# Gather loop of the message blocks on the GpSimd queue: a small scratch tile and a fill between the indirect gathers

A Trainium2 kernel in raw Bass, reviewed for correctness before it was run.

## The reference

~~~python
import numpy as np
import jax
import jax.numpy as jnp
def _softmax(x, axis=-1):
    return jax.nn.softmax(x, axis=axis)
def _gelu(x):
    return jax.nn.gelu(x, approximate=True)
def _silu(x):
    return jax.nn.silu(x)
def _sigmoid(x):
    return jax.nn.sigmoid(x)
def _layernorm(x, axis=-1, eps=1e-05):
    m = jnp.mean(x, axis=axis, keepdims=True)
    v = jnp.var(x, axis=axis, keepdims=True)
    return (x - m) / jnp.sqrt(v + eps)
def _scatter_add(tgt, idx, src, axis=0):
    return tgt.at[idx].add(src)
def _segment_sum(src, seg, n):
    return jax.ops.segment_sum(src, seg, n)
kernel_name = 'mk_gnn_resnorm_d4_gnn_r16_52db4a'
def setup_inputs(seed: int=0):
    np.random.seed(seed)
    _w = jnp.asarray
    def _rec_inputs():
        import jax
        import jax.numpy as jnp
        _gk = jax.random.key(seed)
        x = -0.000202 + 1 * jax.random.normal(jax.random.fold_in(_gk, 1), (6250, 64), jnp.float32)
        src = jax.random.randint(jax.random.fold_in(_gk, 2), (200000,), 0, 6250, jnp.int32)
        dst = jax.random.randint(jax.random.fold_in(_gk, 3), (200000,), 0, 6250, jnp.int32)
        _o = jnp.argsort(dst, stable=True)
        src = src[_o]
        dst = dst[_o]
        edge_attr_32 = 0.000189758 + 1.00013 * jax.random.normal(jax.random.fold_in(_gk, 12), (200000, 32), jnp.float32)
        edge_weight = jax.random.uniform(jax.random.fold_in(_gk, 14), (200000,), jnp.float32, 0.0, 0.999999)
        return (x, src, dst, edge_attr_32, edge_weight)
    x, src, dst, edge_attr_32, edge_weight = _rec_inputs()
    def _L0_gnn_setup():
        import jax, jax.numpy as jnp
        import numpy as np
        N, E, H, F = (6250, 62500, 4, 64)
        D_IN = 64
        def _gat_conv(x, src, dst, W, al, ar, b, act):
            z = (x @ W).reshape(N, H, F)
            el = jnp.sum(z * al, axis=-1)
            er = jnp.sum(z * ar, axis=-1)
            e = jax.nn.leaky_relu(el[src] + er[dst], 0.2)
            m = jax.ops.segment_max(e, dst, num_segments=N)
            ex = jnp.exp(e - m[dst])
            s = jax.ops.segment_sum(ex, dst, num_segments=N)
            alpha = ex / s[dst]
            msg = z[src] * alpha[..., None]
            out = jax.ops.segment_sum(msg, dst, num_segments=N) + b
            return act(out)
        key = jax.random.key(seed)
        ks = jax.random.split(key, 12)
        sc_in = 1.0 / np.sqrt(D_IN)
        sc_f = 1.0 / np.sqrt(F)
        return {'x': jax.random.normal(ks[0], (N, D_IN), jnp.float32), 'src': jax.random.randint(ks[1], (E,), 0, N, jnp.int32), 'dst': jax.random.randint(ks[2], (E,), 0, N, jnp.int32), 'W1': jax.random.normal(ks[3], (D_IN, H * F), jnp.float32) * sc_in, 'al1': jax.random.normal(ks[4], (H, F), jnp.float32) * sc_f, 'ar1': jax.random.normal(ks[5], (H, F), jnp.float32) * sc_f, 'b1': jnp.zeros((H, F), jnp.float32), 'W2': jax.random.normal(ks[6], (F, H * F), jnp.float32) * sc_f, 'al2': jax.random.normal(ks[7], (H, F), jnp.float32) * sc_f, 'ar2': jax.random.normal(ks[8], (H, F), jnp.float32) * sc_f, 'b2': jnp.zeros((H, F), jnp.float32)}
    _L0_gnn_all = _L0_gnn_setup()
    _L0_gnn_in = {k: v for k, v in _L0_gnn_all.items() if k in ('W1', 'al1', 'ar1', 'b1', 'W2', 'al2', 'ar2', 'b2')}
    del _L0_gnn_all
    def _L1_gnn_setup():
        import jax, jax.numpy as jnp
        import numpy as np
        N = 6250
        E = 100000
        D_IN = 64
        D_OUT = 64
        N_LAYERS = 3
        def gcn_conv(x, W, b, src, dst, ew):
            n = x.shape[0]
            loop = jnp.arange(n)
            src2 = jnp.concatenate([src, loop])
            dst2 = jnp.concatenate([dst, loop])
            ew2 = jnp.concatenate([ew, jnp.ones((n,), dtype=x.dtype)])
            deg = jax.ops.segment_sum(ew2, dst2, num_segments=n)
            dinv = jnp.where(deg > 0, jax.lax.rsqrt(deg), 0.0)
            norm = dinv[src2] * ew2 * dinv[dst2]
            h = x @ W
            msg = h[src2] * norm[:, None]
            out = jax.ops.segment_sum(msg, dst2, num_segments=n)
            return out + b
        key = jax.random.key(seed)
        ks = jax.random.split(key, 12)
        x = jax.random.normal(ks[0], (N, D_IN), dtype=jnp.float32)
        edge_index = jax.random.randint(ks[1], (2, E), 0, N, dtype=jnp.int64)
        edge_attr = jax.random.uniform(ks[2], (E,), dtype=jnp.float32)
        W0 = jax.random.normal(ks[3], (D_IN, D_OUT), dtype=jnp.float32) / np.sqrt(D_IN)
        b0 = jnp.zeros((D_OUT,), dtype=jnp.float32)
        W1 = jax.random.normal(ks[4], (D_OUT, D_OUT), dtype=jnp.float32) / np.sqrt(D_OUT)
        b1 = jnp.zeros((D_OUT,), dtype=jnp.float32)
        W2 = jax.random.normal(ks[5], (D_OUT, D_OUT), dtype=jnp.float32) / np.sqrt(D_OUT)
        b2 = jnp.zeros((D_OUT,), dtype=jnp.float32)
        d_cat = D_IN + N_LAYERS * D_OUT
        Wf = jax.random.normal(ks[6], (d_cat, D_OUT), dtype=jnp.float32) / np.sqrt(d_cat)
        bf = jnp.zeros((D_OUT,), dtype=jnp.float32)
        return {'x': x, 'edge_index': edge_index, 'edge_attr': edge_attr, 'W0': W0, 'b0': b0, 'W1': W1, 'b1': b1, 'W2': W2, 'b2': b2, 'Wf': Wf, 'bf': bf}
    _L1_gnn_all = _L1_gnn_setup()
    _L1_gnn_in = {k: v for k, v in _L1_gnn_all.items() if k in ('W0', 'b0', 'W1', 'b1', 'W2', 'b2', 'Wf', 'bf')}
    del _L1_gnn_all
    def _L2_gnn_setup():
        import jax, jax.numpy as jnp
        import numpy as np
        N_NODES = 3125
        N_EDGES = 50000
        D_FEAT = 64
        key = jax.random.key(seed)
        k1, k2 = jax.random.split(key)
        x = jax.random.normal(k1, (N_NODES, D_FEAT), dtype=jnp.float32)
        edge_index = jax.random.randint(k2, (2, N_EDGES), 0, N_NODES, dtype=jnp.int64)
        return {'x': x, 'edge_index': edge_index}
    _L2_gnn_all = _L2_gnn_setup()
    _L2_gnn_in = {k: v for k, v in _L2_gnn_all.items() if k in ()}
    del _L2_gnn_all
    def _L3_gnn_setup():
        import jax, jax.numpy as jnp
        import numpy as np
        EPS = 1e-05
        def _egnn_conv(x, src, dst, edge_attr_emb_src, W, b, bias, n_nodes):
            h = x @ W + b
            msg = h[src] + edge_attr_emb_src
            agg = jax.ops.segment_sum(msg, dst, num_segments=n_nodes) + h
            return jax.nn.relu(agg) + bias
        def _batchnorm(x, gamma, beta):
            mu = jnp.mean(x, axis=0)
            var = jnp.var(x, axis=0)
            return (x - mu) * jax.lax.rsqrt(var + EPS) * gamma + beta
        key = jax.random.key(seed)
        ks = jax.random.split(key, 20)
        N, E, F, ED, H = (6250, 100000, 64, 32, 64)
        inp = {'x': jax.random.normal(ks[0], (N, F), dtype=jnp.float32), 'edge_index': jax.random.randint(ks[1], (2, E), 0, N, dtype=jnp.int64), 'edge_attr': jax.random.normal(ks[2], (E, ED), dtype=jnp.float32), 'W1': jax.random.normal(ks[3], (F, H), dtype=jnp.float32) * (1.0 / np.sqrt(F)), 'b1': jax.random.normal(ks[4], (H,), dtype=jnp.float32) * 0.01, 'We1': jax.random.normal(ks[5], (ED, H), dtype=jnp.float32) * (1.0 / np.sqrt(ED)), 'be1': jax.random.normal(ks[6], (H,), dtype=jnp.float32) * 0.01, 'bias1': jnp.zeros((H,), dtype=jnp.float32), 'W2': jax.random.normal(ks[7], (H, H), dtype=jnp.float32) * (1.0 / np.sqrt(H)), 'b2': jax.random.normal(ks[8], (H,), dtype=jnp.float32) * 0.01, 'We2': jax.random.normal(ks[9], (ED, H), dtype=jnp.float32) * (1.0 / np.sqrt(ED)), 'be2': jax.random.normal(ks[10], (H,), dtype=jnp.float32) * 0.01, 'bias2': jnp.zeros((H,), dtype=jnp.float32), 'g1': jnp.ones((H,), dtype=jnp.float32), 'beta1': jnp.zeros((H,), dtype=jnp.float32), 'g2': jnp.ones((H,), dtype=jnp.float32), 'beta2': jnp.zeros((H,), dtype=jnp.float32)}
        return inp
    _L3_gnn_all = _L3_gnn_setup()
    _L3_gnn_in = {k: v for k, v in _L3_gnn_all.items() if k in ('W1', 'b1', 'We1', 'be1', 'bias1', 'W2', 'b2', 'We2', 'be2', 'bias2', 'g1', 'beta1', 'g2', 'beta2')}
    del _L3_gnn_all
    return {'x': x, 'src': src, 'dst': dst, 'edge_attr_32': edge_attr_32, 'edge_weight': edge_weight, 'L0_gnn_W1': _L0_gnn_in['W1'], 'L0_gnn_al1': _L0_gnn_in['al1'], 'L0_gnn_ar1': _L0_gnn_in['ar1'], 'L0_gnn_b1': _L0_gnn_in['b1'], 'L0_gnn_W2': _L0_gnn_in['W2'], 'L0_gnn_al2': _L0_gnn_in['al2'], 'L0_gnn_ar2': _L0_gnn_in['ar2'], 'L0_gnn_b2': _L0_gnn_in['b2'], 'L1_gnn_W0': _L1_gnn_in['W0'], 'L1_gnn_b0': _L1_gnn_in['b0'], 'L1_gnn_W1': _L1_gnn_in['W1'], 'L1_gnn_b1': _L1_gnn_in['b1'], 'L1_gnn_W2': _L1_gnn_in['W2'], 'L1_gnn_b2': _L1_gnn_in['b2'], 'L1_gnn_Wf': _L1_gnn_in['Wf'], 'L1_gnn_bf': _L1_gnn_in['bf'], 'L3_gnn_W1': _L3_gnn_in['W1'], 'L3_gnn_b1': _L3_gnn_in['b1'], 'L3_gnn_We1': _L3_gnn_in['We1'], 'L3_gnn_be1': _L3_gnn_in['be1'], 'L3_gnn_bias1': _L3_gnn_in['bias1'], 'L3_gnn_W2': _L3_gnn_in['W2'], 'L3_gnn_b2': _L3_gnn_in['b2'], 'L3_gnn_We2': _L3_gnn_in['We2'], 'L3_gnn_be2': _L3_gnn_in['be2'], 'L3_gnn_bias2': _L3_gnn_in['bias2'], 'L3_gnn_g1': _L3_gnn_in['g1'], 'L3_gnn_beta1': _L3_gnn_in['beta1'], 'L3_gnn_g2': _L3_gnn_in['g2'], 'L3_gnn_beta2': _L3_gnn_in['beta2']}
def reference(x, src, dst, edge_attr_32, edge_weight, L0_gnn_W1, L0_gnn_al1, L0_gnn_ar1, L0_gnn_b1, L0_gnn_W2, L0_gnn_al2, L0_gnn_ar2, L0_gnn_b2, L1_gnn_W0, L1_gnn_b0, L1_gnn_W1, L1_gnn_b1, L1_gnn_W2, L1_gnn_b2, L1_gnn_Wf, L1_gnn_bf, L3_gnn_W1, L3_gnn_b1, L3_gnn_We1, L3_gnn_be1, L3_gnn_bias1, L3_gnn_W2, L3_gnn_b2, L3_gnn_We2, L3_gnn_be2, L3_gnn_bias2, L3_gnn_g1, L3_gnn_beta1, L3_gnn_g2, L3_gnn_beta2):
    import jax
    import jax.numpy as jnp
    def _L0_gnn_ref(x, src, dst, W1, al1, ar1, b1, W2, al2, ar2, b2):
        import jax, jax.numpy as jnp
        import numpy as np
        N, E, H, F = (6250, 62500, 4, 64)
        D_IN = 64
        def _gat_conv(x, src, dst, W, al, ar, b, act):
            z = (x @ W).reshape(N, H, F)
            el = jnp.sum(z * al, axis=-1)
            er = jnp.sum(z * ar, axis=-1)
            e = jax.nn.leaky_relu(el[src] + er[dst], 0.2)
            m = jax.ops.segment_max(e, dst, num_segments=N)
            ex = jnp.exp(e - m[dst])
            s = jax.ops.segment_sum(ex, dst, num_segments=N)
            alpha = ex / s[dst]
            msg = z[src] * alpha[..., None]
            out = jax.ops.segment_sum(msg, dst, num_segments=N) + b
            return act(out)
        h = _gat_conv(x, src, dst, W1, al1, ar1, b1, jnp.tanh)
        h = h.mean(axis=-2)
        h = _gat_conv(h, src, dst, W2, al2, ar2, b2, lambda v: v)
        return h.mean(axis=-2)
    def _L1_gnn_ref(x, edge_index, edge_attr, W0, b0, W1, b1, W2, b2, Wf, bf):
        import jax, jax.numpy as jnp
        import numpy as np
        N = 6250
        E = 100000
        D_IN = 64
        D_OUT = 64
        N_LAYERS = 3
        def gcn_conv(x, W, b, src, dst, ew):
            n = x.shape[0]
            loop = jnp.arange(n)
            src2 = jnp.concatenate([src, loop])
            dst2 = jnp.concatenate([dst, loop])
            ew2 = jnp.concatenate([ew, jnp.ones((n,), dtype=x.dtype)])
            deg = jax.ops.segment_sum(ew2, dst2, num_segments=n)
            dinv = jnp.where(deg > 0, jax.lax.rsqrt(deg), 0.0)
            norm = dinv[src2] * ew2 * dinv[dst2]
            h = x @ W
            msg = h[src2] * norm[:, None]
            out = jax.ops.segment_sum(msg, dst2, num_segments=n)
            return out + b
        src, dst = (edge_index[0], edge_index[1])
        xs = [x]
        for W, b in ((W0, b0), (W1, b1), (W2, b2)):
            xs.append(jax.nn.relu(gcn_conv(xs[-1], W, b, src, dst, edge_attr)))
        h = jnp.concatenate(xs, axis=-1)
        return h @ Wf + bf
    def _L2_gnn_ref(x, edge_index):
        import jax, jax.numpy as jnp
        import numpy as np
        N_NODES = 3125
        N_EDGES = 50000
        D_FEAT = 64
        src, dst = (edge_index[0], edge_index[1])
        msg = x[src]
        out = jax.ops.segment_sum(msg, dst, num_segments=x.shape[0])
        return out
    def _L3_gnn_ref(x, edge_index, edge_attr, W1, b1, We1, be1, bias1, W2, b2, We2, be2, bias2, g1, beta1, g2, beta2):
        import jax, jax.numpy as jnp
        import numpy as np
        EPS = 1e-05
        def _egnn_conv(x, src, dst, edge_attr_emb_src, W, b, bias, n_nodes):
            h = x @ W + b
            msg = h[src] + edge_attr_emb_src
            agg = jax.ops.segment_sum(msg, dst, num_segments=n_nodes) + h
            return jax.nn.relu(agg) + bias
        def _batchnorm(x, gamma, beta):
            mu = jnp.mean(x, axis=0)
            var = jnp.var(x, axis=0)
            return (x - mu) * jax.lax.rsqrt(var + EPS) * gamma + beta
        N = x.shape[0]
        src, dst = (edge_index[0], edge_index[1])
        ea1 = edge_attr @ We1 + be1
        h = _egnn_conv(x, src, dst, ea1, W1, b1, bias1, N)
        h = _batchnorm(h, g1, beta1)
        ea2 = edge_attr @ We2 + be2
        h = _egnn_conv(h, src, dst, ea2, W2, b2, bias2, N)
        h = _batchnorm(h, g2, beta2)
        return h
    edge_index = jnp.stack([src, dst])
    x = _layernorm(x + _L0_gnn_ref(x, src, dst, L0_gnn_W1, L0_gnn_al1, L0_gnn_ar1, L0_gnn_b1, L0_gnn_W2, L0_gnn_al2, L0_gnn_ar2, L0_gnn_b2), axis=-1)
    x = _layernorm(x + _L1_gnn_ref(x, edge_index, edge_weight, L1_gnn_W0, L1_gnn_b0, L1_gnn_W1, L1_gnn_b1, L1_gnn_W2, L1_gnn_b2, L1_gnn_Wf, L1_gnn_bf), axis=-1)
    x = _layernorm(x + _L2_gnn_ref(x, edge_index), axis=-1)
    x = _layernorm(x + _L3_gnn_ref(x, edge_index, edge_attr_32, L3_gnn_W1, L3_gnn_b1, L3_gnn_We1, L3_gnn_be1, L3_gnn_bias1, L3_gnn_W2, L3_gnn_b2, L3_gnn_We2, L3_gnn_be2, L3_gnn_bias2, L3_gnn_g1, L3_gnn_beta1, L3_gnn_g2, L3_gnn_beta2), axis=-1)
    return x
_drawn_inputs = setup_inputs
def setup_inputs(seed=0):
    import zlib
    import numpy as np
    out = dict(_drawn_inputs(seed))
    spreads = {'L0_gnn_b1': (0.0, 0.1),
     'L0_gnn_b2': (0.0, 0.1),
     'L1_gnn_b0': (0.0, 0.1),
     'L1_gnn_b1': (0.0, 0.1),
     'L1_gnn_b2': (0.0, 0.1),
     'L1_gnn_bf': (0.0, 0.1),
     'L3_gnn_bias1': (0.0, 0.8),
     'L3_gnn_bias2': (0.0, 0.8),
     'L3_gnn_g1': (1.0, 0.2),
     'L3_gnn_beta1': (0.0, 0.1),
     'L3_gnn_g2': (1.0, 0.2),
     'L3_gnn_beta2': (0.0, 0.1)}
    factors = {'L0_gnn_ar1': 8.0,
     'L0_gnn_al2': 6.185,
     'L0_gnn_ar2': 8.0,
     'L3_gnn_b1': 3.343,
     'L3_gnn_b2': 2.966,
     'L3_gnn_be2': 2.742}
    for name, (base, spread) in spreads.items():
        noise = np.random.default_rng([zlib.crc32(name.encode()), seed]).standard_normal(out[name].shape)
        drawn = base * np.exp(spread * noise) if base else spread * noise
        out[name] = jnp.asarray(drawn.astype(out[name].dtype))
    for name, factor in factors.items():
        out[name] = (out[name] * factor).astype(out[name].dtype)
    return out
~~~

## The kernel before

This version passed the check below.

Parts that the change does not touch are left out, as marked.

~~~python
import numpy as np
import concourse.bass as bass
from concourse import mybir
from contextlib import ExitStack
F32 = mybir.dt.float32
I32 = mybir.dt.int32
F16 = mybir.dt.float16
BF16 = mybir.dt.bfloat16
ALU = mybir.AluOpType
ACT = mybir.ActivationFunctionType
AX = mybir.AxisListType
N = 6250
E = 200000
F = 64
H = 4
ED = 32
P = 128
EC = 1568
EP = P * EC
WN = 10
WG = 5
NG = 5
GN = WN * WG
BN = GN * NG
NT = BN // 2
T = N // NT
B = N // BN
NW = N // WN
NGR = N // GN
CH = 3
CAP = CH * P
WH = H * WN
TW = 3
KEY = 510
KPN = KEY // WN
REC = 5
XC = F + 1 + H
EF = ED + 2
EC3 = CH * EF
AGG = F + 1
QC = 1 + 2 * F
GS = 3
OHS = 5
KILO = 1024
TH = T // 2
NSL = 3
UNIT = 6
LOW = 2048.0
TQ = -(-WG * WH // 32)
EWS = 512.0
XTOP = 14
BK = 16
BLK = P * BK
NBLK = EP // BLK
RING = 3
LEAD = 6
HEAD = 16
STEPS = 8
BQ = 32
PER_BLOCK = STEPS * NGR // NBLK
BIG = 1.0e30
RND = 12582912.0
LN_EPS = 1e-05
BN_EPS = 1e-05
def build(nc, a):
    ctx = ExitStack()
    with ctx:
        def dram(name, shape, dt=F32):
            return nc.dram_tensor(name, shape, dt, kind="Internal").ap()
        def sem(name):
            return ctx.enter_context(nc.semaphore(name))
        rec_d = dram("rec_d", [EP, REC])
        max_d = dram("max_d", [1, NW * WH])
        table_d = dram("table_d", [N, XC])
        er_d = dram("er_d", [N, H])
        msg_d = dram("msg_d", [EP, XC])
        agg_d = dram("agg_d", [AGG, H, N])
        adj_w_d = dram("adj_w_d", [NGR, P, 2, 2, TH, GN], F16)
        adj_c_d = dram("adj_c_d", [NGR, P, T, GN], F16)
        adj_k_d = dram("adj_k_d", [NGR, P, T, GN], F16)
        ptr_d = dram("ptr_d", [1, NW + 1])
        items_d = dram("items_d", [4, NW], I32)
        ptri_d = dram("ptri_d", [1, NW + 1], I32)
        need_d = dram("need_d", [1, NW], I32)
        pace_d = dram("pace_d", [2, NBLK], I32)
        SB = 53000
        arena = ctx.enter_context(nc.sbuf_tensor("arena", [P, SB], F32))
        top = [0]
        def at(off, parts, *dims):
            n = int(np.prod(dims))
            assert off + n <= SB, (off, n)
            v = arena[0:parts, off:off + n]
            if len(dims) == 1:
                return v
            names = "abcde"[:len(dims)]
            return v.rearrange(f"p ({' '.join(names)}) -> p {' '.join(names)}",
                               **{names[i]: dims[i] for i in range(1, len(dims))})
        def new(parts, *dims):
            off = top[0]
            top[0] += (int(np.prod(dims)) + 7) // 8 * 8
            return at(off, parts, *dims)
        x_sb = new(NT, T, F)
        dinv = new(NT, T)
        ident = new(P, P)
        ones = new(P, P)
        iota_wn = new(P, WN)
        iota_key = new(P, T * WN // 2).bitcast(F16)
        iota_lo = new(P, P // 2).bitcast(F16)
        n_items = new(1, 1).bitcast(I32)
        ews = new(P, 4)
        own_chunk = new(EC3, CH)
        seg_off = top[0]
        seg_t = new(EC3, N)
        nover, cum, offv = (at(seg_off + i * 640, NT, NW) for i in range(3))
        lists = arena[P - 1:P, seg_off + 1920:seg_off + 1920 + 6 * 640 + 2 * NBLK].bitcast(I32)
        ptr_row = lists[:, 0:NW + 1]
        items = lists[:, 640:640 + 4 * NW]
        need_row = lists[:, 5 * 640:5 * 640 + NW]
        pace_row = lists[:, 6 * 640:6 * 640 + 2 * NBLK].rearrange("p (l j) -> p l j", j=NBLK)
        small_off = top[0]
        win_node = new(P, NW)
        fixed = top[0]
        xt_off = top[0]
        xt = new(NT, T, XC)
        ring = at(xt_off, P, RING, BK * XC)
        row_idx = new(P, EC).bitcast(I32)
        idx_cur = new(P, RING, BK).bitcast(I32)
        er_sb = new(NT, T, H)
        wgat = new(AGG, H, AGG)
        vw = new(F, 2, 2 * H)
        gbias = new(NT, H * F)
        rec_sl = new(P, NG, WG, CH * REC)
        ef_sl = new(P, 3, WG, CH * EF)
        rows_top = top[0]
        rows_sl = new(P, NG, WG, CH, XC)
        er_sl = new(P, NG, GN * H)
        ckey = new(P, NG, WG * CH)
        cdl = new(P, WG * CH)
        coh = new(P, NG, WG * CH, WN)
        pen = new(P, WG * CH, WN)
        lg = new(P, WG, CH, H, WN)
        top_e = new(P, TQ * BQ)
        top_q = new(P, TQ * BQ)
        top_p = new(P, TQ)
        top_r = new(BQ, P // BQ, TQ)
        top_m = new(P, TQ)
        top_b = new(P, 2, TQ * BQ)
        top_s = new(TW * WH, 2)
        diag = new(TW * WH, 2, TW * WH)
        gd = new(P, GS, WG * CH, WH)
        grh = new(P, NG, WG * CH, WH)
        gst = new(AGG, NG, H, GN)
        top_o = new(P, 3, WH)
        ov_agg = new(AGG, WH)
        oh_top = top[0]
        col_oh = new(P, OHS, CH, T * WN // 2).bitcast(F16)
        row_oh = new(P, OHS, CH, 3, P // 2).bitcast(F16)
        over = top[0]
        stage_w = new(P, 3, 2 * T * GN // 2).bitcast(F16).rearrange("p s (h l t n) -> p s h l t n", h=2, l=2, n=GN)
        stage_c = new(P, 3, T * GN // 2).bitcast(F16).rearrange("p s (t n) -> p s t n", n=GN)
        assert top[0] <= SB, top[0]
        wv = at(oh_top, F, 2, H * F)
        alr = at(oh_top + 2 * H * F, F, 4, H * F)
        vprod = at(oh_top + 6 * H * F, F, 4, H * F)
        over_stage = over
        top[0] = oh_top + 10 * H * F
        rec_all = new(P, EC, REC)
        tmp = [at(rows_top + i * EC, P, EC) for i in range(3)] + [new(P, EC)]
        src_idx = new(P, EC).bitcast(I32)
        part = new(P, EC // 2).bitcast(F16)
        ptrb = new(NT, NW + 1)
        iota_nw = new(NT, NW)
        onesw = new(NT, NW)
        needf = new(NT, 5)
        need_i = new(NT, 5).bitcast(I32)
        pace_f = new(NBLK, 2)
        pace_i = new(NBLK, 2).bitcast(I32)
        kid = new(NT, 5)
        itf = new(NT, 4, 5)
        iti = new(NT, 4, 5).bitcast(I32)
        ptr_i = new(NT, 5).bitcast(I32)
        itw = new(NT, 5)
        assert top[0] <= SB, top[0]
        top[0] = rows_top + 3 * EC
        heads = new(NT, EC)
        heads_f = new(NT, EC)
        junk = heads
        thr = new(NT, 5)
        cnt = new(NT, 5)
        rowi = new(NT, 5).bitcast(I32)
        rowd = new(NT, 5, P).bitcast(I32)
        rowf = new(NT, 5, P)
        cnt2 = new(NT, 5)
        ptr_f = new(NT, 5)
        ptr_end = new(1, 1)
        assert top[0] <= oh_top, (top[0], oh_top)
        xT_sb = at(seg_off, F, N)
        over = over_stage
        top[0] = over
        agg_sl = new(AGG, NG, H, BN)
        srec = new(NT, 2, H)
        yv = new(NT, NG, 2, H * F)
        yt = new(NT, NG, 2, H * F)
        hm = new(NT, NG, 2, F)
        hT = new(F, BN)
        ov_w = at(over, P, T * WN).bitcast(F16).rearrange("p (h l t n) -> p h l t n", h=2, l=2, n=WN)
        ov_sw = at(over + 3300, P, T * WN)
        ov_c = at(over + 500, P, T * WN // 2).bitcast(F16)
        ov_k = at(over + 750, P, T * WN // 2).bitcast(F16)
        ov_sum = at(over + 1000, P, T * WN)
        ov_kf = at(over + 1500, P, T * WN)
        zeros = at(over + 2000, P, T * GN // 2).bitcast(F16)
        top[0] = small_off
        own_w = new(NT, P // 2).bitcast(F16)
        own_c = new(NT, P // 2).bitcast(F16)
        scl = new(P, 6, 2)
        xmax = new(P, 4)
        xd = new(NT, 2, 2, F)
        xd_hl = new(NT, 2, 2 * F).bitcast(F16).rearrange("p b (t f) -> p b t f", f=2 * F)
        aggs = new(2 * F, BN)
        assert top[0] - small_off >= NW
        wcc = new(2 * F, 3, F)
        wconv = new(2 * F, 3, F)
        wf = new(F, 4, F)
        we = new(EC3, QC)
        bconv = new(NT, 12, F)
        bsum = new(EF, 2, 2 * F)
        yc = new(NT, 2, F)
        yT = new(F, 2, BN)
        stat = new(NT, 8, F)
        colm = new(NT, 4, T)
        segb = new(EC3, BN)
        top[0] = max(top[0], fixed)
        hout = new(NT, T, F)
        per_node = new(NT, T, QC)
        xin_off = top[0]
        xin = new(NT, T, F)
        x_alt = at(xin_off, NT, T, F).bitcast(F16)
        low_off = top[0]
        facc = new(NT, T, F)
        x_two = new(NT, T, F).bitcast(F16)
        sq = new(NT, T, F)
        x_one = new(NT, T, F).bitcast(F16)
        slot_off = [top[0] + i * (NG * T * GN // 2 + 6) for i in range(2)]
        top[0] += 2 * (NG * T * GN // 2 + 6)
        def weight_slot(off):
            return at(off, P, NG * T * GN // 2).bitcast(F16).rearrange("p (g l t n) -> p g l t n", g=NG, l=2, n=GN)
        def count_slot(off):
            return at(off, P, NG * T * GN // 2).bitcast(F16).rearrange("p (g t n) -> p g t n", g=NG, n=GN)
        w_slots = [weight_slot(o) for o in (slot_off[0], slot_off[1], seg_off)]
        c_slots = [count_slot(o) for o in (slot_off[0], slot_off[1], low_off)]
        extra = at(seg_off, 2 * F, N)
        assert top[0] <= SB, top[0]
        bank = [ctx.enter_context(nc.psum_tensor(f"bank{i}", [P, 512], F32)) for i in range(8)]
        def bc(ap, axis, n):
            v = ap.unsqueeze(axis)
            shape = list(v.shape)
            shape[axis] = n
            return v.to_broadcast(shape)
        S = {}
        def s(name):
            if name not in S:
                S[name] = sem(name)
            return S[name]
        for names in (
            "dve_step hi_evacuated prep_step consts_made pool_const  idx_here msg_ready edges_loaded heads_loaded weights_loaded x_loaded rec_stored "
            "ptr_rows_here ptr_back items_out items_back xT_loaded "
            "wgat_loaded el_psum table_made table_stored er_stored "
            "onehot_made rows_weighted adj_psum adj_evacuated seg_evacuated ov_loaded ov_onehot ov_weighted ov_psum ov_added "
            "ov_stored logits_made exp_made win_psum win_evac "
            "ga_loaded ga_top ga_topt ga_diag ga_topp ga_logits ga_exp ga_psum ga_added "
            "ga_stored gat_psum gat_y gat_tanh gat_h gat_hT gat_hTc gat_v gat_xt "
            "gat_done conv_w we_made we_here pn_copied pn_psum pn_evac out_stored ln_var ln_std passed_sp passed_pool "
            "ov_cleared ov_zeroed ex_loaded ex_again ex_psum ex_done cnt_evacuated low_free top_x top_xt top_xb x_hl x_low cv_self cv_psum cv_aggc cv_y cv_ev cv_yT cv_yTc cv_f cv_done bn_sum bn_mean bn_var bn_std "
        ).split():
            s(names)
        rec_loaded = [sem(f"rec_loaded{i}") for i in range(NG)]
        rec_used = [sem(f"rec_used{i}") for i in range(NG)]
        gathered = [sem(f"gathered{i}") for i in range(RING)]
        msg_stored = [sem(f"msg_stored{i}") for i in range(RING)]
        rows_loaded = [sem(f"rows_loaded{i}") for i in range(NG)]
        top_stored = [sem(f"top_stored{i}") for i in range(2)]
        adj_loaded = [sem(f"adj_loaded{i}") for i in range(NG)]
        adj_used = [sem(f"adj_used{i}") for i in range(NG)]
        adj_stored = [sem(f"adj_stored{i}") for i in range(3)]
        win_stored = [sem(f"win_stored{i}") for i in range(NG)]
        agg_loaded = [sem(f"agg_loaded{i}") for i in range(NG)]
        agg_used = [sem(f"agg_used{i}") for i in range(NG)]
        cv_loaded = [sem(f"cv_loaded{i}") for i in range(NSL)]
        cv_used = [sem(f"cv_used{i}") for i in range(NSL)]
        block = ctx.enter_context(nc.Block())
        def edge_rows(dram_ap, off):
            return dram_ap[bass.ds(off, CAP), :].rearrange("(p c) f -> p (c f)", c=CH)
        def nodes(dram_ap):
            return dram_ap.rearrange("(t p) f -> p t f", p=NT)
        def flat(ap):
            k = len(ap.shape) - 1
            if k == 1:
                return ap
            names = "abcde"[:k]
# ... lines 301 to 345 left out
        PREP = {name: i + 1 for i, name in enumerate(("wgat_cleared", "v_made", "ptr_rows_wanted", "ew_max", "ew_top", "rec_made", "ptr_made", "items_made", "pace_made"))}
# ... lines 347 to 439 left out
        NG_PAR = ((NG + 1) // 2, NG // 2)
        ADJ = (tuple(range(0, NG, 2)), tuple(range(1, NG, 2)))
        ADJ_BASE = (0, B * len(ADJ[0]))
# ... lines 443 to 480 left out
        LOADS = 16 * WG
        ROWS = 16 * (WG + 1)
        AHEAD = 1
# ... lines 484 to 502 left out
                    for i in range(4):
                        sp.dma_start(ov_w[:, i // 2, i % 2], weight_window(group, node, i)).then_inc(s("ov_loaded"), 16)
                    for d, o in ((adj_c_d, ov_c), (adj_k_d, ov_k)):
                        sp.dma_start(o.rearrange("p (t n) -> p t n", n=WN), adj_window(d, group, node)).then_inc(s("ov_loaded"), 16)
                    sp.wait_ge(s("ov_added"), k + 1)
                    for i in range(4):
                        sp.dma_start(weight_window(group, node, i), ov_w[:, i // 2, i % 2]).then_inc(s("ov_stored"), 16)
                    for d, o in ((adj_c_d, ov_c), (adj_k_d, ov_k)):
                        sp.dma_start(adj_window(d, group, node), o.rearrange("p (t n) -> p t n", n=WN)).then_inc(s("ov_stored"), 16)
                    wait_reg(sp, s("ov_stored"), k * 96 + 96)
        def agg_window(node):
            return agg_d[:, :, bass.ds(node, WN)]
        def win_overflow_sync(sp, layer):
            count = sp.value_load(n_items, min_val=0, max_val=NW)
            with sp.If(count > 0):
                with sp.Fori(0, count) as k:
                    off = item(sp, 0, k, EP - CAP)
                    win = item(sp, 1, k, NW - 1)
                    node = win * WN
                    tops = max_d[:, bass.ds(win * WH, WH)]
                    sp.dma_start(rec_sl[:, 0, 0, :], edge_rows(rec_d, off)).then_inc(s("ga_loaded"), 16)
                    sp.dma_start(rows_sl[:, 0, 0].rearrange("p c x -> p (c x)"), edge_rows(msg_d, off)).then_inc(s("ga_loaded"), 16)
                    sp.dma_start(er_sl[:, 0, 0:WN * H], er_d[bass.ds(node, WN), :].rearrange("n h -> (n h)").unsqueeze(0).to_broadcast([P, WN * H])).then_inc(s("ga_loaded"), 16)
                    sp.dma_start(top_o[:, 0, :], tops.to_broadcast([P, WH])).then_inc(s("ga_loaded"), 16)
                    sp.dma_start(ov_agg.rearrange("p (h n) -> p h n", h=H), agg_window(node)).then_inc(s("ga_loaded"), 16)
                    sp.wait_ge(s("ga_added"), ga_base(sp, layer) + k + 1)
                    sp.dma_start(agg_window(node), ov_agg.rearrange("p (h n) -> p h n", h=H)).then_inc(s("ga_stored"), 16)
                    sp.dma_start(tops, top_o[0:1, 1, :]).then_inc(s("ga_stored"), 16)
                    wait_reg(sp, s("ga_stored"), (ga_base(sp, layer) + k) * 32 + 32)
        def ga_base(eng, layer):
            return eng.value_load(n_items, min_val=0, max_val=NW) if layer else 0
        def gat_banks(u):
            return ((bank[0], bank[1]), (bank[2], bank[3]), (bank[6], bank[7]))[u % 3]
        def gat_sync(sp, layer):
            for i in rounds(sp, B // NG, layer == 0):
                for u in range(NG):
                    sp.wait_ge(agg_used[u], i + layer * (B // NG))
                    sp.dma_start(agg_sl[:, u], agg_d[:, :, bass.ds(i * (NG * BN) + u * BN, BN)]).then_inc(agg_loaded[u], 16)
        def conv_weights_sync(sp):
            q = s("conv_w")
            for i in range(3):
                for part in range(2):
                    sp.dma_start(wconv[part * F:(part + 1) * F, i, :], a[f"L1_gnn_W{i}"]).then_inc(q, 16)
            for i in range(2):
                for part in range(2):
                    sp.dma_start(wcc[part * F:(part + 1) * F, 1 + i, :], a[f"L3_gnn_W{i + 1}"]).then_inc(q, 16)
            sp.dma_start(wf, a["L1_gnn_Wf"].rearrange("(i k) f -> k i f", k=F)).then_inc(q, 16)
            for i, n in enumerate(("L1_gnn_b0", "L1_gnn_b1", "L1_gnn_b2", "L1_gnn_bf", "L3_gnn_b1", "L3_gnn_b2", "L3_gnn_bias1", "L3_gnn_bias2",
                                   "L3_gnn_g1", "L3_gnn_beta1", "L3_gnn_g2", "L3_gnn_beta2")):
                sp.dma_start(bconv[:, i, :], a[n].unsqueeze(0).to_broadcast([NT, F])).then_inc(q, 16)
            for i in range(2):
                sp.dma_start(we[0:ED, 1 + i * F:1 + (i + 1) * F], a[f"L3_gnn_We{i + 1}"]).then_inc(q, 16)
                sp.dma_start(bsum[ED:ED + 1, 0, i * F:(i + 1) * F], a[f"L3_gnn_b{i + 1}"].unsqueeze(0)).then_inc(q, 16)
                sp.dma_start(bsum[ED:ED + 1, 1, i * F:(i + 1) * F], a[f"L3_gnn_be{i + 1}"].unsqueeze(0)).then_inc(q, 16)
        CONV_W = 16 * (6 + 4 + 1 + 12 + 6)
        def extra_sync(sp, n):
            count = sp.value_load(n_items, min_val=0, max_val=NW)
            with sp.If(count > 0):
                sp.wait_ge(s("cv_done"), n + 1)
                with sp.Fori(0, B) as b:
                    sp.dma_start(c_slots[0], adj_k_d[bass.ds(b * NG, NG), :, :, :].rearrange("g p t n -> p g t n")).then_inc(s("ex_loaded"), 16)
                    wait_reg(sp, s("ex_psum"), b + ((n - 3) * B + 1))
                if kept(n):
                    again = [block_of(n, 0, j) for j in range(NSL) if slot_of(n, j) == 0][0]
                    sp.dma_start(c_slots[0], adj_c_d[again * NG:(again + 1) * NG, :, :, :].rearrange("g p t n -> p g t n")).then_inc(s("ex_again"), 16)
        def conv_sync(sp, n):
            for i, u in batches(sp):
                b = block_of(n, i, u)
                for at_, half in enumerate(halves(n) if n < 3 else (0,)):
                    piece = u * (2 if n < 3 else 1) + at_
                    if kept(n) and first(i) and piece < NSL:
                        continue
                    slot, uses, loads = slot_uses(n, i, piece)
                    if not (isinstance(uses, int) and uses == 0):
                        wait_reg(sp, cv_used[slot], uses)
                    if n < 3:
                        if n == 0 and slot == 2 and first(i):
                            sp.wait_ge(s("pn_copied"), B)
                        for g in range(NG):
                            sp.dma_start(flat(w_slots[slot][:, g]), adj_w_d[bass.ds(b * NG + g, 1), :, half, :, :, :].rearrange("g p l t n -> p (g l t n)")).then_inc(cv_loaded[slot], 16)
                    else:
                        if n == 3 and slot == 2 and first(i):
                            sp.wait_ge(s("low_free"), 1)
                        for g in range(NG):
                            sp.dma_start(flat(c_slots[slot][:, g]), adj_c_d[bass.ds(b * NG + g, 1), :, :, :].rearrange("g p t n -> p (g t n)")).then_inc(cv_loaded[slot], 16)
        @block.sync
        def _(sp):
            logit_weights_sync(sp)
            prep_sync(sp)
            gat_weights_sync(sp, 0)
            win_sync(sp, 0)
            win_overflow_sync(sp, 0)
            gat_sync(sp, 0)
            gat_weights_sync(sp, 1)
            table_sync(sp, 1)
            win_sync(sp, 1)
            adj_overflow_sync(sp)
            win_overflow_sync(sp, 1)
            gat_sync(sp, 1)
            sp.wait_ge(s("gat_done"), 2)
            for n in range(6):
                if n >= 3:
                    extra_sync(sp, n)
                conv_sync(sp, n)
            sp.wait_ge(s("cv_done"), 7)
            sp.dma_start(nodes(a["out"]), x_sb).then_inc(s("out_stored"), 16)
            sp.wait_ge(s("out_stored"), 16)
        def consts_pool(pool):
            g = nc.gpsimd
            g.iota(iota_wn, [[1, WN]], base=0, channel_multiplier=0, allow_small_or_imprecise_dtypes=True)
            g.iota(iota_key, [[1, T * WN]], base=0, channel_multiplier=0, allow_small_or_imprecise_dtypes=True)
            g.iota(iota_lo, [[1, P]], base=0, channel_multiplier=0, allow_small_or_imprecise_dtypes=True)
            g.iota(win_node, [[WN, NW]], base=0, channel_multiplier=0, allow_small_or_imprecise_dtypes=True)
            g.memset(ones, 1.0)
            g.memset(ident, 0.0).then_inc(s("pool_const"), 1)
            pool.wait_ge(s("pool_const"), 1)
            g.affine_select(out=ident, in_=ident, compare_op=ALU.not_equal, fill=1.0, base=0, pattern=[[-1, P]], channel_multiplier=1).then_inc(s("consts_made"), 1)
            g.iota(thr, [[WN * NT, 5]], base=0, channel_multiplier=WN, allow_small_or_imprecise_dtypes=True)
            g.iota(kid, [[NT, 5]], base=0, channel_multiplier=1, allow_small_or_imprecise_dtypes=True)
            g.iota(iota_nw, [[1, NW]], base=0, channel_multiplier=0, allow_small_or_imprecise_dtypes=True)
            g.memset(onesw, 1.0).then_inc(s("consts_made"), 1)
            pool.wait_ge(s("prep_step"), PREP["ptr_rows_wanted"])
            for c in range(5):
                g.indirect_dma_start(rowd[:, c, :], None, a["dst"], bass.IndirectOffsetOnAxis(ap=rowi[:, c:c + 1], axis=0)).then_inc(s("ptr_rows_here"), 16)
        def blocks_pool(pool, layer):
            g_ = nc.gpsimd
            uses_before = [layer * len(range(i, NBLK, RING)) for i in range(RING)]
            def store(j, i, uses):
                wait_reg(pool, gathered[i], uses * (16 * BK) + 16 * BK)
                g_.dma_start(msg_d[bass.ds(j * BLK, BLK), :].rearrange("(p k) f -> p (k f)", k=BK), ring[:, i]).then_inc(msg_stored[i], 16)
            def ready(i, uses):
                wait_reg(pool, msg_stored[i], uses * 16 + 16)
                pool.sem_inc(s("msg_ready"), 1)
            def block(j, i, uses, former):
                if not isinstance(j, int) or j >= RING or layer:
                    place = pool.value_load(pace_row[0:1, layer, bass.ds(j, 1)], min_val=1, max_val=HEAD + 2 * NGR * STEPS + PER_BLOCK)
                else:
                    place = None
                g_.tensor_copy(idx_cur[:, i], row_idx[:, bass.ds(j * BK, BK)]).then_inc(s("idx_here"), 1)
                wait_reg(pool, s("idx_here"), j + (layer * NBLK + 1))
                for k in range(BK):
                    if place is not None and k % 2 == 0:
                        wait_reg(pool, s("dve_step"), place + k * PER_BLOCK // BK)
                    g_.indirect_dma_start(ring[:, i, k * XC:(k + 1) * XC], None, table_d, bass.IndirectOffsetOnAxis(
                        ap=idx_cur[:, i, k:k + 1], axis=0)).then_inc(gathered[i], 16)
                    if former is not None and k == BK // 8:
                        store(j - 1, (i - 1) % RING, former)
                    if former is not None and k == BK // 2:
                        ready((i - 1) % RING, former)
            def former_uses(it, i):
                return it + uses_before[(i - 1) % RING] - (1 if i == 0 else 0)
            pool.wait_ge(s("table_stored"), 16 * (layer + 1))
            if layer == 0:
                for i in range(RING):
                    block(i, i, 0, None if i == 0 else 0)
                pool.wait_ge(s("items_back"), 32)
            for it in (rounds(pool, NBLK // RING) if layer else range_from_one(pool, NBLK // RING)):
                for i in range(RING):
                    block(it * RING + i, i, it + uses_before[i], None if first(it) and i == 0 else former_uses(it, i))
            it = NBLK // RING
            for i in range(NBLK % RING):
                block(it * RING + i, i, it + uses_before[i], former_uses(it, i))
            last = NBLK - 1
            store(last, last % RING, last // RING + uses_before[last % RING])
            ready(last % RING, last // RING + uses_before[last % RING])
        @block.gpsimd
        def _(pool):
            consts_pool(pool)
            pool.wait_ge(s("prep_step"), PREP["rec_made"])
            for layer in range(2):
                blocks_pool(pool, layer)
        v = nc.vector
        def power_of_two(d, out, value):
            v.tensor_scalar(out.bitcast(I32), value.bitcast(I32), 0x7F800000, None, ALU.bitwise_and)
            d.drain()
        def over_power(out, power, log):
            v.tensor_scalar(out.bitcast(I32), power.bitcast(I32), -1.0, float((log + 254) << 23), ALU.mult, ALU.add)
        def prep_vector(d):
            d.wait_ge(s("edges_loaded"), 48)
            hi, dst, ew = tmp[3], tmp[2], tmp[1]
            srcf, t0 = rec_all[:, :, 0], rec_all[:, :, 1]
            v.scalar_tensor_tensor(hi, ew, -1.0, ew, ALU.mult, ALU.max)
            v.tensor_copy(srcf, src_idx)
            v.tensor_copy(dst, tmp[0].bitcast(I32))
            d.drain()
            v.tensor_reduce(ews[:, 3:4], hi, AX.X, ALU.max)
            d.drain().then_inc(s("prep_step"), 1)
            v.tensor_scalar(hi, srcf, 1.0 / NT, 0.5 / NT - 0.5, ALU.mult, ALU.add)
            v.tensor_scalar(tmp[0], dst, 1.0 / WN, 0.5 / WN - 0.5, ALU.mult, ALU.add)
            v.tensor_copy(rec_all[:, :, 4], dst)
            d.drain()
            d.wait_ge(s("top_xt"), 1)
            v.tensor_reduce(ews[0:1, 2:3], bank[6][0:1, 0:P], AX.X, ALU.max)
            d.drain()
            v.tensor_scalar(ews[0:1, 2:3], ews[0:1, 2:3], 1.0, None, ALU.max)
            d.drain().then_inc(s("prep_step"), 1)
            v.tensor_scalar(hi, hi, RND, None, ALU.add)
            v.tensor_scalar(tmp[0], tmp[0], RND, None, ALU.add)
            d.drain()
            v.tensor_scalar(hi, hi, -RND, None, ALU.add)
            v.tensor_scalar(tmp[0], tmp[0], -RND, None, ALU.add)
            d.drain()
            d.wait_ge(s("top_xb"), 1)
            v.tensor_copy(ews[:, 2:3], bank[6][:, 256:257])
            d.drain()
            power_of_two(d, ews[:, 3:4], ews[:, 2:3])
            over_power(ews[:, 0:1], ews[:, 3:4], 9)
            v.tensor_scalar(ews[:, 2:3], ews[:, 3:4], LOW / EWS, None, ALU.mult)
            d.drain()
            v.tensor_scalar(ews[:, 1:2], ews[:, 0:1], 1.0 / LOW, None, ALU.mult)
            v.tensor_scalar(part, ew, ews[:, 0:1], None, ALU.mult)
            v.scalar_tensor_tensor(t0, hi, -float(NT), srcf, ALU.mult, ALU.add)
            d.drain()
            v.tensor_copy(rec_all[:, :, 2], part)
            v.scalar_tensor_tensor(srcf, tmp[0], float(KEY - WN), dst, ALU.mult, ALU.add)
            d.drain()
            v.scalar_tensor_tensor(part, ew, ews[:, 0:1], rec_all[:, :, 2], ALU.mult, ALU.subtract)
            v.scalar_tensor_tensor(srcf, hi, float(WN), srcf, ALU.mult, ALU.add)
            v.scalar_tensor_tensor(row_idx, t0, float(T), hi, ALU.mult, ALU.add)
            d.drain()
            v.tensor_copy(rec_all[:, :, 3], part)
            d.drain().then_inc(s("prep_step"), 1)
        def ptr_vector(d):
            d.wait_ge(s("heads_loaded"), 16)
            d.wait_ge(s("consts_made"), 2)
            v.tensor_copy(heads_f, heads.bitcast(I32))
            d.drain()
            for c in range(5):
                v.tensor_scalar(junk, heads_f, thr[:, c:c + 1], None, ALU.is_lt, ALU.add, accum_out=cnt[:, c:c + 1])
                d.drain()
            v.tensor_scalar(cnt, cnt, -1.0, 0.0, ALU.add, ALU.max)
            d.drain()
            v.tensor_copy(rowi, cnt).then_inc(s("prep_step"), 1)
        def starts_vector(d):
            d.wait_ge(s("ptr_rows_here"), 80)
            v.tensor_copy(rowf, rowd)
            d.drain()
            for c in range(5):
                v.tensor_scalar(junk[:, 0:P], rowf[:, c, :], thr[:, c:c + 1], None, ALU.is_lt, ALU.add, accum_out=cnt2[:, c:c + 1])
                d.drain()
            v.scalar_tensor_tensor(ptr_f, cnt, float(P), cnt2, ALU.mult, ALU.add)
            v.memset(ptr_end, float(E))
            d.drain()
            v.tensor_copy(ptr_i, ptr_f)
            v.tensor_scalar(needf, ptr_f, 1.0 / BLK, (CAP - 0.5) / BLK - 0.5, ALU.mult, ALU.add)
            d.drain()
            v.tensor_scalar(needf, needf, RND, None, ALU.add)
            d.drain()
            v.tensor_scalar(needf, needf, 1.0 - RND, None, ALU.add)
            d.drain()
            v.tensor_copy(need_i, needf)
            d.drain().then_inc(s("prep_step"), 1)
        def items_vector(d):
            d.wait_ge(s("ptr_back"), 48)
            v.tensor_tensor(nover, ptrb[:, 1:NW + 1], ptrb[:, 0:NW], ALU.subtract)
            d.drain()
            v.tensor_scalar(nover, nover, 1.0 / CAP, -0.5 / CAP - 0.5, ALU.mult, ALU.add)
            d.drain()
            v.tensor_scalar(nover, nover, RND, None, ALU.add)
            d.drain()
            v.tensor_scalar(nover, nover, -RND, 0.0, ALU.add, ALU.max)
            d.drain()
            v.tensor_tensor_scan(cum, onesw, nover, 0.0, ALU.mult, ALU.add)
            d.drain()
            v.tensor_copy(n_items, cum[0:1, NW - 1:NW])
            v.tensor_tensor(nover, cum, nover, ALU.subtract)
            for c in range(5):
                v.tensor_scalar(junk[:, 0:NW], cum, kid[:, c:c + 1], None, ALU.is_le, ALU.add, accum_out=itw[:, c:c + 1])
                d.drain()
            v.tensor_scalar(offv, nover, -float(CAP), float(CAP), ALU.mult, ALU.add)
            d.drain()
            v.tensor_tensor(offv, offv, ptrb[:, 0:NW], ALU.add)
            d.drain()
            for c in range(5):
                v.scalar_tensor_tensor(junk[:, 0:NW], iota_nw, itw[:, c:c + 1], offv, ALU.is_equal, ALU.mult, accum_out=itf[:, 0, c:c + 1])
                d.drain()
            v.scalar_tensor_tensor(itf[:, 0, :], kid, float(CAP), itf[:, 0, :], ALU.mult, ALU.add)
            v.tensor_copy(itf[:, 1, :], itw)
            v.tensor_scalar(itf[:, 2, :], itw, 1.0 / WG, 0.5 / WG - 0.5, ALU.mult, ALU.add)
            d.drain()
            v.tensor_scalar(itf[:, 2, :], itf[:, 2, :], RND, None, ALU.add)
            d.drain()
            v.tensor_scalar(itf[:, 2, :], itf[:, 2, :], -RND, None, ALU.add)
            d.drain()
            v.scalar_tensor_tensor(itf[:, 3, :], itf[:, 2, :], -float(WG), itw, ALU.mult, ALU.add)
            d.drain()
            v.tensor_scalar(itf[:, 3, :], itf[:, 3, :], float(WN), None, ALU.mult)
            d.drain()
            v.tensor_copy(iti, itf)
            d.drain().then_inc(s("prep_step"), 1)
        def pace_vector(d):
# ... lines 794 to 1148 left out
        LN_BLOCKS = 2
# ... lines 1150 to 1761 left out
_OUT = ((N, F), "float32")
def kernel(**inputs):
# ... lines 1764 to 1786 left out
    for k, v in g.items():
        arrays[f"in_{k}"] = v
        aps[k] = nc.dram_tensor(f"in_{k}", v.shape, mybir.dt.from_np(v.dtype), kind="ExternalInput").ap()
    aps["out"] = nc.dram_tensor("out_0", _OUT[0], F32, kind="ExternalOutput").ap()
# ... lines 1791 to 1794 left out
~~~

## The change

The GpSimd queue gathers 16 rows per partition of `table_d` for every block of 2048 edges, one indirect DMA per row. The change puts a small compute instruction, a fill of a private 128-column scratch tile, behind each gather. This spaces the gathers out on the queue that also generates their descriptors. The scratch gets its own place in the arena just before `oh_top`, and nothing reads it, so the results should stay the same.

~~~diff
--- before.py
+++ after.py
@@ -151,8 +151,9 @@
         grh = new(P, NG, WG * CH, WH)
         gst = new(AGG, NG, H, GN)
         top_o = new(P, 3, WH)
         ov_agg = new(AGG, WH)
+        spacer = new(P, P)
         oh_top = top[0]
         col_oh = new(P, OHS, CH, T * WN // 2).bitcast(F16)
         row_oh = new(P, OHS, CH, 3, P // 2).bitcast(F16)
         over = top[0]
@@ -644,8 +645,9 @@
                     if place is not None and k % 2 == 0:
                         wait_reg(pool, s("dve_step"), place + k * PER_BLOCK // BK)
                     g_.indirect_dma_start(ring[:, i, k * XC:(k + 1) * XC], None, table_d, bass.IndirectOffsetOnAxis(
                         ap=idx_cur[:, i, k:k + 1], axis=0)).then_inc(gathered[i], 16)
+                    g_.memset(spacer, 0.0)
                     if former is not None and k == BK // 8:
                         store(j - 1, (i - 1) % RING, former)
                     if former is not None and k == BK // 2:
                         ready((i - 1) % RING, former)
~~~

## The check

The check is the build for the chip, then a run in the instruction-level simulator with its race detector on. The run must end, and the outputs must be finite and agree with the reference within bounds. The ways it can end:

A. it passes
B. a data race: two accesses to the same memory (SBUF, PSUM or DRAM) that nothing orders, a PSUM bank conflict among them
C. a semaphore race: a wait that different increments can meet, or an increment or clear that is not ordered with a wait and can change what the wait sees
D. deadlock or hang: instructions wait on each other for ever, whether the build finds the cycle, the simulator stops, or the run times out
E. NaN or inf turns up in an output or on the way
F. wrong values: finite, but they differ from the reference by more than the check allows
G. a read of memory that was never written or still holds another tile's data, or an access out of bounds
H. the build refuses the kernel: no space, an operand or instruction that the hardware rules do not allow, or a check of the builder such as low-precision accumulation
I. the chip stops the program with an error

## The review, before the run

**Space.** `rows_top` is 18480 and `ov_agg` ends at 33408, so `spacer` takes words 33408 to 33536. `oh_top` moves from 33408 to 33536 and `over` from 40040 to 40168.
- The staging tiles now end at 51424.
- The prep overlay (`rec_all` to `itw`) ends at 49856.
- The GAT overlay ends at about 51192.
- The convolution layout starts from `small_off`, does not move, and ends at 52616.

All are under `SB = 53000`. The moved views are all built relative to `oh_top` or `over`. The build should accept it, and a GpSimd fill of an fp32 SBUF tile is legal.

**Aliases while the gathers run.** The first blocks overlap the DVE prep work. `heads` to `ptr_end` occupies 23184 to 27648, and `tmp[0..2]` ends at 23184. `wv`, `alr` and `vprod` start at the new `oh_top`. None touches `spacer`, so the zeros overwrite no live data in this phase.

**Semaphores.** The fill carries no increment. `gathered` still gets 16*BK = 256 per block, and `msg_stored`, `idx_here` and `msg_ready` keep their counts. No new wait exists, so the pacing on `dve_step` gains no cycle. About 2*98*16 = 3136 short fills only add time.

**Fill against fill.** This is the least trusted place. Every trip writes the same 128 columns on all partitions with `g_.memset(spacer, 0.0)`. For odd k, the only thing between one fill and the next is an indirect DMA issue. For even k there may be a wait on `dve_step`, which counts DVE progress and says nothing of GpSimd. The only wait that could retire earlier fills is `idx_here`, once per block, through the in-order `tensor_copy`. Up to 16 fills per block therefore write the same bytes with nothing ordering them.

The rest of the kernel treats such pairs as hazards. The loops over `junk` put `d.drain()` inside every trip, although the `accum_out` columns are disjoint and only the `junk` write repeats. In `consts_pool`, the fill of `ident` is followed by `pool.wait_ge(s("pool_const"), 1)` before the same engine touches it again. On silicon each Q7 core rewrites its own partitions with the same zeros, so the values are harmless. A detector that asks for an ordering between overlapping writes would still report it.

**Last fill against the convolution phase.** `spacer` lies wholly inside `x_two` (30504 to 33704) and inside the count slot at `low_off` (27304 to 33554). After the final gather of layer 1 the queue waits on `gathered`, issues the store, waits on `msg_stored`, and runs `pool.sem_inc(s("msg_ready"), 1)`. Those waits follow DMAs, not the fill. The PSUM page of the Trainium skill says an increment on a sequencer-only instruction fires once earlier work is dispatched, not completed. No later GpSimd engine instruction carries an increment. Formally the last fill is thus unordered with the first write of `x_two` or of that count slot, though in time it is long over.

**Other items.** The gathers read `idx_cur`, protected by `idx_here` as before. `ring` reuse is unchanged. There is no new read, so no unwritten memory is consumed. Numerics are untouched.

**What could still make it pass.** The detector may treat two writes of one in-order engine as ordered, and count the DMA issue or `sem_inc` as following the fill. Then both suspicions vanish and the result matches the previous version.

Chances: A 35%, B 58%, C 1%, D 2%, E 0.5%, F 1%, G 0.5%, H 1.5%, I 0.5%.

Forecast: B.

## The result

The version failed with a data race.

~~~text
RaceCondition: Single-core race (core 0)
WRITE(arena) without proper synchronization with prior op WRITE(arena) which is Pool instruction #24, but this WRITE is only synchronized with Pool instructions through #22.
Prior Instruction I-6376 :  PL Memset out=[dt.float32@arena_set+33408:[[53000, 128], [1, 128]]] mode=Const constant=0 
Current Instruction I-6380 :  PL Memset out=[dt.float32@arena_set+33408:[[53000, 128], [1, 128]]] mode=Const constant=0 
~~~

## The repair

A later version passed the same check. Against the failing version:

~~~diff
--- before.py
+++ after.py
@@ -146,19 +146,18 @@
         top_m = new(P, TQ)
         top_b = new(P, 2, TQ * BQ)
         top_s = new(TW * WH, 2)
         diag = new(TW * WH, 2, TW * WH)
         gd = new(P, GS, WG * CH, WH)
         grh = new(P, NG, WG * CH, WH)
         gst = new(AGG, NG, H, GN)
         top_o = new(P, 3, WH)
         ov_agg = new(AGG, WH)
-        spacer = new(P, P)
         oh_top = top[0]
         col_oh = new(P, OHS, CH, T * WN // 2).bitcast(F16)
         row_oh = new(P, OHS, CH, 3, P // 2).bitcast(F16)
         over = top[0]
         stage_w = new(P, 3, 2 * T * GN // 2).bitcast(F16).rearrange("p s (h l t n) -> p s h l t n", h=2, l=2, n=GN)
         stage_c = new(P, 3, T * GN // 2).bitcast(F16).rearrange("p s (t n) -> p s t n", n=GN)
         assert top[0] <= SB, top[0]
         wv = at(oh_top, F, 2, H * F)
         alr = at(oh_top + 2 * H * F, F, 4, H * F)
@@ -633,26 +632,26 @@
                 g_.dma_start(msg_d[bass.ds(j * BLK, BLK), :].rearrange("(p k) f -> p (k f)", k=BK), ring[:, i]).then_inc(msg_stored[i], 16)
             def ready(i, uses):
                 wait_reg(pool, msg_stored[i], uses * 16 + 16)
                 pool.sem_inc(s("msg_ready"), 1)
             def block(j, i, uses, former):
                 if not isinstance(j, int) or j >= RING or layer:
                     place = pool.value_load(pace_row[0:1, layer, bass.ds(j, 1)], min_val=1, max_val=HEAD + 2 * NGR * STEPS + PER_BLOCK)
                 else:
                     place = None
-                g_.tensor_copy(idx_cur[:, i], row_idx[:, bass.ds(j * BK, BK)]).then_inc(s("idx_here"), 1)
-                wait_reg(pool, s("idx_here"), j + (layer * NBLK + 1))
                 for k in range(BK):
-                    if place is not None and k % 2 == 0:
-                        wait_reg(pool, s("dve_step"), place + k * PER_BLOCK // BK)
+                    if k % 2 == 0:
+                        if place is not None:
+                            wait_reg(pool, s("dve_step"), place + k * PER_BLOCK // BK)
+                        g_.tensor_copy(idx_cur[:, i, k:k + 2], row_idx[:, bass.ds(j * BK + k, 2)]).then_inc(s("idx_here"), 1)
+                        wait_reg(pool, s("idx_here"), j * (BK // 2) + (layer * NBLK * (BK // 2) + k // 2 + 1))
                     g_.indirect_dma_start(ring[:, i, k * XC:(k + 1) * XC], None, table_d, bass.IndirectOffsetOnAxis(
                         ap=idx_cur[:, i, k:k + 1], axis=0)).then_inc(gathered[i], 16)
-                    g_.memset(spacer, 0.0)
                     if former is not None and k == BK // 8:
                         store(j - 1, (i - 1) % RING, former)
                     if former is not None and k == BK // 2:
                         ready((i - 1) % RING, former)
             def former_uses(it, i):
                 return it + uses_before[(i - 1) % RING] - (1 if i == 0 else 0)
             pool.wait_ge(s("table_stored"), 16 * (layer + 1))
             if layer == 0:
                 for i in range(RING):
~~~

## Which parts matter

Each of these was run through the same check:

- only the part of the repair at lines 642 to 649 (from `g_.tensor_copy(idx_cur[:, i], row_idx[:, bass.ds(j * BK, BK)]).then_in`) of the failing version: passed the check

## Why

The fault is the added line `g_.memset(spacer, 0.0)` inside `for k in range(BK):`. On every trip it writes the same 128 columns on all 128 partitions, and within a block nothing waits for one fill before the next is issued. The line carries no `.then_inc`, so no wait can name it directly.

Between two fills of one block there is little that orders anything.
- `g_.indirect_dma_start(...)` increments `gathered[i]`, which the queue waits on only in `store`, called from the next block or, for the last block, after the loops. Where `former` is set, that wait comes after the fill at k = 2, and the wait of `ready` on `msg_stored` after the fill at k = 8. Both follow DMAs.
- `wait_reg(pool, s("dve_step"), ...)` comes at even k and only where `place` is set. It follows DVE progress, not GpSimd progress.
- `wait_reg(pool, s("idx_here"), ...)` stands once per block, ahead of the k loop, and follows the `tensor_copy`.

In code order, the first such pair is the fill at k = 0 and the fill at k = 1 of the first block of layer 0. There `place` and `former` are both None, so only an indirect gather lies between them.

The message names this kind of pair. Both instructions are `PL Memset` writes of `arena_set+33408`, 128 columns on 128 partitions. Word 33408 is where `spacer = new(P, P)` falls, directly after `ov_agg`. The prior fill is Pool instruction #24, while the later one is "only synchronized with Pool instructions through #22". So the detector does not accept queue order on the GpSimd engine as an ordering of these two overlapping writes. The numbers are not counted out to a trip here, and the message does not give one.

The repair makes three edits:
- It deletes `g_.memset(spacer, 0.0)`. This removes both writes of the reported pair and every other pair of that kind.
- It splits the index copy into eight two-column copies per block. Each carries `.then_inc(s("idx_here"), 1)`, and each is followed by a wait for `j * (BK // 2) + (layer * NBLK * (BK // 2) + k // 2 + 1)`. This puts a GpSimd compute instruction ahead of every second gather. Within a block each copy writes its own columns of `idx_cur`, and each is waited on before the next.
- It deletes the allocation `spacer = new(P, P)`.

The first two sit in the part at lines 642 to 649, and that part alone passed with the allocation still in place. The allocation and the shift of `oh_top` by 128 words therefore have nothing to do with the failure.

The version before the change had the single copy per block and neither spacer line, and it passed as well. So the split copy is not needed to remove the race. Deleting the fill alone, with the old copy and the allocation kept, was not run, but those two passes leave little doubt about it.

The repair cures the report by removing the unordered accesses; it does not hide them. Keeping the fill, with an increment and a wait after each one, would be another route (not run).

The tool stopped at its first report. No run shows whether the last fill would also have been reported against the convolution buffers that later cover words 33408 to 33536.

## On a chip

Wrong values from the reported pair are unlikely: both fills store 0.0, nothing reads `spacer`, and the GPSIMD Engine Reference of the Trainium skill says each Q7 core serves its own 16 partitions and starts the next instruction after its share of the last. The report is then mainly the checker's objection. Whether the last fill could land late, on top of convolution data in the same words, is not shown; the code holds no semaphore on it.

## The review in hindsight

The forecast was right, and on this kind of pair. The deciding step was to list what stands between one `g_.memset(spacer, 0.0)` and the next and to ask of each wait whose progress it follows: `dve_step` follows DVE, and `idx_here` comes once per block. The list was not complete: where `former` is set, the waits of `store` and `ready` stand after the fills at k = 2 and k = 8, so "For odd k, the only thing between one fill and the next is an indirect DMA issue" does not hold at k = 3 and k = 9. Those waits follow DMAs, so the conclusion stands. The computed offset, words 33408 to 33536, is the address in the tool's message.

The review then used the kernel's own habits as evidence of what the detector demands: `d.drain()` between repeated writes of `junk`, and the wait on `pool_const` after the fill of `ident`. That evidence was in the code before any run, and it could have carried more than 58 percent.

The 35 percent left for a pass rested on the idea that the detector "may treat two writes of one in-order engine as ordered". The message rejects that idea. The second suspicion, the last fill against the convolution buffers, stays unconfirmed, because the run stopped earlier.

## What to carry to other kernels

When an instruction is added only for its timing, check what it writes as strictly as any other output: a scratch tile that nobody reads still has write-after-write pairs. In this check, two overlapping writes on the GpSimd queue were reported as a race because nothing the later one was synchronized with covered the first; queue order alone was not enough. For each wait between them, ask which engine's or DMA's progress it follows. Spacing work is safer as useful instructions that write separate bytes within a block and are each waited on, as in the split `tensor_copy`; the reuse of those bytes in later blocks still has to be checked.
